# A change to a kernel

A Trainium2 kernel in raw Bass for eight cores. Each change is traced through the code before it is run; then its result is given, and at the end why.

## The inputs

From the reference program:

~~~python
kernel_name = 'mk_recurrent_d1_jaxref_2048_8c30a0'
def setup_inputs(seed: int = 0):
    np.random.seed(seed)
    _w = jnp.asarray
    def _L0_attn_setup():
        import jax, jax.numpy as jnp
        import numpy as np
        B, S, H, D = (2, 4096, 16, 128)
        HID = H * D
        C = 128
        EPS = 1e-06
        key = jax.random.key(seed)
        ks = jax.random.split(key, 9)
        sc = 0.02
        w = lambda k: jax.random.normal(k, (HID, HID), jnp.float32) * sc
        return {'x': jax.random.normal(ks[0], (B, S, HID), jnp.float32), 'Wq': w(ks[1]), 'bq': jnp.zeros((HID,), jnp.float32), 'Wk': w(ks[2]), 'bk': jnp.zeros((HID,), jnp.float32), 'Wv': w(ks[3]), 'bv': jnp.zeros((HID,), jnp.float32), 'Wo': w(ks[4]), 'bo': jnp.zeros((HID,), jnp.float32)}
    _L0_attn_in = _L0_attn_setup()
    def _L0_ffn_setup():
        import jax, jax.numpy as jnp
        import numpy as np
        EPS = 1e-05
        key = jax.random.key(seed)
        k1, k2 = jax.random.split(key)
        B, S, D_IN, D_OUT = (8, 2048, 2048, 2048)
        x = jax.random.normal(k1, (B, S, D_IN), dtype=jnp.float32)
        W = jax.random.normal(k2, (D_IN, D_OUT), dtype=jnp.float32)
        ln_w = jnp.ones((D_IN,), dtype=jnp.float32)
        ln_b = jnp.zeros((D_IN,), dtype=jnp.float32)
        return {'x': x, 'W': W, 'ln_w': ln_w, 'ln_b': ln_b}
    _L0_ffn_in = _L0_ffn_setup()
    _d = {
        "L0_attn_x": _L0_attn_in["x"],
        "L0_attn_Wq": _L0_attn_in["Wq"],
        "L0_attn_bq": _L0_attn_in["bq"],
        "L0_attn_Wk": _L0_attn_in["Wk"],
        "L0_attn_bk": _L0_attn_in["bk"],
        "L0_attn_Wv": _L0_attn_in["Wv"],
        "L0_attn_bv": _L0_attn_in["bv"],
        "L0_attn_Wo": _L0_attn_in["Wo"],
        "L0_attn_bo": _L0_attn_in["bo"],
        "L0_ffn_W": _L0_ffn_in["W"],
        "L0_ffn_ln_w": _L0_ffn_in["ln_w"],
        "L0_ffn_ln_b": _L0_ffn_in["ln_b"],
    }
    _x0 = _d["L0_attn_x"]
    _d["L0_attn_x"] = jax.random.normal(jax.random.fold_in(jax.random.key(seed), 1), (8, 4096, 2048), dtype=_x0.dtype)
    del _x0
    return _d
~~~

## The kernel

This version passes the check below. Parts that the changes do not touch are left out, as marked.

~~~python
import numpy as np
import ml_dtypes
from contextlib import ExitStack
import concourse.bass as bass
import concourse.mybir as mybir
from concourse.bass_utils import run_bass_kernel_spmd
F32 = mybir.dt.float32
BF16 = mybir.dt.bfloat16
AF = mybir.ActivationFunctionType
ALU = mybir.AluOpType
AX = mybir.AxisListType.X
S = 4096
D = 2048
H = 16
T = 1024
NP = S // T
NT = D // 128
MT = T // 128
EPS_LN = 1e-5
EPS_AT = 1e-6
N_CORES = 8
NG = 160
QK0 = 32
# ... lines 24 to 29 stand in the diff
TERN_AT = {tern_slot(hb): hb for hb in range(32)}
C_AT = {tern_slot(8 * n + 7) + 2: n for n in range(4)}
B_AT = {tern_slot(8 * n + 7) + 3: n for n in range(4)}
def abs_step(a):
# ... lines 34 to 40 stand in the diff
    n, m = divmod(i - FO0, 16)
    return n, m % 8, m >= 8
def turn_of_banks():
    turn = []
    for g in range(NP * NG):
        turn.append(("g", g))
        t = g - QK0
        if t == SCALE_SLOT:
            turn.append(("scale", 0))
        if t in C_AT:
            turn.append(("c", C_AT[t]))
        if t in B_AT:
            turn.append(("b", B_AT[t]))
# ... lines 54 to 59 stand in the diff
    hh, r = divmod(t, 4)
    def head(h, s):
        return (h, s) if 0 <= h < H else None
    if r == 0:
        return head(hh - 2, 1), head(hh - 1, 0), None
    if r == 1:
        return None, None, head(hh - 1, 0)
    if r == 2:
        return head(hh - 1, 0), head(hh - 1, 1), None
    return None, None, head(hh - 1, 1)
def build_nc():
    nc = bass.Bass("TRN2", target_bir_lowering=False, dynamic_dma_scratch_size=8192)
    x_in = nc.dram_tensor("x", [S, D], F32, kind="ExternalInput")
    y_out = nc.dram_tensor("y", [S, D], F32, kind="ExternalOutput")
    wv_in = nc.dram_tensor("w_v", [4, 128, 8192], F32, kind="ExternalInput")
    wqk_in = nc.dram_tensor("w_qk", [8, 128, 8192], F32, kind="ExternalInput")
    wo_in = nc.dram_tensor("w_o", [4, 128, 8192], F32, kind="ExternalInput")
    wf_in = nc.dram_tensor("w_f", [4, 128, 8192], F32, kind="ExternalInput")
    bq_in = nc.dram_tensor("b_q", [128, NT], F32, kind="ExternalInput")
    bk_in = nc.dram_tensor("b_k", [128, NT], F32, kind="ExternalInput")
    bv_in = nc.dram_tensor("b_v", [128, D], F32, kind="ExternalInput")
    bo_in = nc.dram_tensor("b_o", [128, D], F32, kind="ExternalInput")
    lnw_in = nc.dram_tensor("lnw", [128, NT], F32, kind="ExternalInput")
    lnb_in = nc.dram_tensor("lnb", [128, NT], F32, kind="ExternalInput")
    identb_in = nc.dram_tensor("identb", [128, 128], BF16, kind="ExternalInput")
    maskb_in = nc.dram_tensor("maskb", [128, 128], BF16, kind="ExternalInput")
    wscf = nc.dram_tensor("wscf", [4, 128, 8192], BF16, kind="Internal")
    with ExitStack() as ctx:
        e_ = ctx.enter_context
# ... lines 89 to 95 stand in the diff
        xy = [sb(f"xy{i}", [128, 512], F32) for i in range(4)]
        identb = sb("identb_s", [128, 128], BF16)
        maskb = sb("maskb_s", [128, 128], BF16)
        ones_b = sb("ones_b", [128, 128], BF16)
        ones_f = sb("ones_f", [128, 128], F32)
        bq = sb("bq", [128, NT], F32)
# ... lines 102 to 108 stand in the diff
        mv = [sb(f"mv{i}", [128, 2], F32) for i in range(2)]
# ... lines 110 to 116 stand in the diff
        thr = sb("thr", [128, 2], F32)
        with ExitStack() as cx:
            ee = [sb(f"ee{i}", [128, 512], F32, cx) for i in range(2)]
            er = [sb(f"er{i}", [128, 512], F32, cx) for i in range(2)]
        with ExitStack() as cx:
            tf = [sb(f"tf{i}", [128, 512], F32, cx) for i in range(2)]
            to = [sb(f"to{i}", [128, 512], F32, cx) for i in range(2)]
            with ExitStack() as cy:
                qh = [sb(f"qh{i}", [128, T], BF16, cy) for i in range(2)]
# ... lines 126 to 152 stand in the diff
            return e_(nc.semaphore(name))
        s_id = sem("id")
        s_ini = sem("ini")
        s_w = [[sem(f"w{i}_{j}") for j in range(4)] for i in range(3)]
        s_x = [sem(f"x{i}") for i in range(4)]
        s_xt = [sem(f"xt{i}") for i in range(2)]
# ... lines 159 to 164 stand in the diff
        s_scl = sem("scl")
        s_tr = sem("tr")
        s_cmm = sem("cmm")
        s_bmm = sem("bmm")
# ... lines 169 to 175 stand in the diff
        s_silu = sem("silu")
        s_abs = sem("abs")
        s_wp = sem("wp")
# ... lines 179 to 186 stand in the diff
        s_r2 = sem("r2")
        s_vseq = sem("vseq")
        s_vini = sem("vini")
        s_lnb = sem("lnb")
        s_kq = sem("kq")
        s_vev = sem("vev")
        s_fev = sem("fev")
        s_oev = sem("oev")
# ... lines 195 to 203 stand in the diff
        s_bn = sem("bn")
        s_xn = sem("xn")
        s_ter = sem("ter")
        s_wsum = sem("wsum")
        s_thr = sem("thr")
        INI_ALL = 5 * 16
        def xbuf(p):
# ... lines 211 to 216 stand in the diff
        @block.sync
        def _(sync):
            def load_first(m):
                if m >= 4:
                    sync.wait_ge(s_xn, m - 3)
                sync.dma_start(out=xfirst[m % 4][:, :],
                               in_=x_in[m * 128:(m + 1) * 128, :]
                               ).then_inc(s_x[m % 4], 16)
# ... lines 225 to 230 stand in the diff
                               ).then_inc(s_x[g % 2], 16)
            def transpose_x(g):
                p, m = divmod(g, MT)
                if m == 0:
# ... lines 235 to 241 stand in the diff
                k = p * 8 + e
                if 2 <= e < 6:
                    sync.wait_ge(s_vev, p * 32 + (e - 1) * 8)
                elif e >= 6:
                    sync.wait_ge(s_oev, p * 32 + (e - 5) * 8)
                elif p > 0:
                    sync.wait_ge(s_oev, (p - 1) * 32 + (e + 3) * 8)
                src = (bv_in, bo_in)[e // 4]
                n = e % 4
                sync.dma_start(
# ... lines 252 to 257 stand in the diff
                    sync.wait_ge(s_xn, MT)
                elif k < 18:
                    sync.wait_ge(s_abs, k - 1)
                else:
                    sync.wait_ge(s_wst[k % 2], 16 * ((k - 16) // 2))
                sync.dma_start(out=stg[k % 2][:, :],
                               in_=wf_in[n, :, q * D:(q + 1) * D]
                               ).then_inc(s_stg[k % 2], 16)
            def store_piece(b):
                n, q = divmod(b, 4)
                sync.wait_ge(s_wp, 2 * b + 2)
                sync.dma_start(out=wscf[n, :, q * D:(q + 1) * D],
                               in_=wpr[b % 2][:, 0:D]
                               ).then_inc(s_wst[b % 2], 16)
            def load_xr(p, n, m):
# ... lines 273 to 275 left out
                g = p * MT + m
# ... lines 277 to 279 left out
            def ternary(i):
                t = i - QK0
                if i == 13:
                    sync.wait_ge(s_mm, 12)
# ... lines 284 to 300 left out
            load_bias(0, 1)
            for m in range(4, MT):
                load_first(m)
            for p in range(NP):
                for i in range(NG):
                    if p == 0:
# ... lines 307 to 312 stand in the diff
                    if not o and m < 4:
                        load_xr(p, n, m)
                    if o and 2 <= m < 6:
                        load_xr(p, n, m + 2)
                    if i + 5 in LN_AT[p]:
                        load_x(LN_AT[p][i + 5])
# ... lines 319 to 326 left out
        def _(gpsimd):
            def load_chunk(c):
                p, ci = divmod(c, NCHUNK)
                sl = c % 3
                if c >= 3:
                    gpsimd.wait_ge(s_mm, 8 * (c - 2))
# ... lines 333 to 344 left out
                for j in range(4):
                    gpsimd.dma_start(out=ring[sl][:, j * D:(j + 1) * D],
                                     in_=src[:, j * D:(j + 1) * D]
                                     ).then_inc(s_w[sl][j], 16)
            def store_y(k):
                pn, m = divmod(k, 8)
                p, n = divmod(pn, 4)
                g = p * MT + m
# ... lines 353 to 359 left out
            gpsimd.wait_ge(s_mm, 6)
            load_chunk(2)
            for p in range(NP):
                for i in range(NG):
# ... lines 364 to 366 left out
                    k = p * NG + i - 1
                    if k > FO0 and (k % NG == NG - 1 or i - 1 >= FO0):
                        n, m, o = of_fo(k % NG)
                        if o:
                            store_y((k // NG * 4 + n) * 8 + m)
# ... lines 372 to 375 left out
        def _(scalar):
            chain = 0
            def chained(i):
                nonlocal chain
                chain += 1
                i.then_inc(s_aseq, 1)
                scalar.wait_ge(s_aseq, chain)
            def ln_rs(g):
                i = g % 2
                p, m = divmod(g, MT)
                r2c = (p % 2) * MT + m
                scalar.wait_ge(s_bn, g + 1)
                chained(scalar.activation(lst[i][:, 0:1], mv[i][:, 1:2], AF.Ln,
                                          bias=eps_ln[:, :]))
                scalar.activation(lst[i][:, 1:2], lst[i][:, 0:1], AF.Exp, scale=-0.5
                                  ).then_inc(s_r, 1)
                chained(scalar.activation(lst[i][:, 2:3], lst[i][:, 0:1], AF.Exp,
                                          scale=-1.0))
                chained(scalar.activation(lst[i][:, 3:4], mv[i][:, 1:2], AF.Ln,
                                          bias=eps_ln[:, :], scale=lst[i][:, 2:3]))
                scalar.activation(r2[:, r2c:r2c + 1], lst[i][:, 3:4], AF.Exp,
                                  scale=-0.5).then_inc(s_r2, 1)
            def evict_qk(p, t):
                h, r = divmod(t, 4)
# ... lines 400 to 406 stand in the diff
                    scalar.wait_ge(s_yd, p * 32)
                scalar.activation(ee[j % 2][:, :], bank[:, :], AF.Exp,
# ... lines 409 to 423 stand in the diff
                elif u >= 32:
# ... lines 425 to 439 stand in the diff
                    state_rest(unit(p, *kv))
            def silu(p, n, m):
                j = (p * 4 + n) * 8 + m
                scalar.wait_ge(s_fev, j + 1)
                if j >= 8:
                    scalar.wait_ge(s_yd, j - 7)
                scalar.activation(sg[m][:, :], tf[j % 2][:, :], AF.Silu
# ... lines 447 to 451 left out
            def weigh_piece(hb):
                b = hb // 2
                scalar.wait_ge(s_ter, hb + 1)
                for i in range(2):
                    c0 = (hb % 2) * 1024 + i * 512
                    k = (2 * hb + i) % 16
                    last = scalar.activation(
                        wpr[b % 2][:, c0:c0 + 512],
                        tern[b % 4][:, c0:c0 + 512], AF.Copy, scale=lnw[:, k:k + 1])
                last.then_inc(s_wp, 1)
            def ternary(i):
                t = i - QK0
                if i in ABS_AT:
                    abs_piece(ABS_AT[i])
                if t - 1 in TERN_AT:
                    weigh_piece(TERN_AT[t - 1])
                if t in C_AT:
                    n = C_AT[t]
# ... lines 470 to 488 stand in the diff
                last.then_inc(s_xc, 1)
            scalar.dma_start(out=identb[:, :], in_=identb_in[:, :]).then_inc(s_id, 16)
            scalar.dma_start(out=maskb[:, :], in_=maskb_in[:, :]).then_inc(s_ini, 16)
            scalar.dma_start(out=bq[:, :], in_=bq_in[:, :]).then_inc(s_ini, 16)
            scalar.dma_start(out=bk[:, :], in_=bk_in[:, :]).then_inc(s_ini, 16)
            scalar.dma_start(out=lnw[:, :], in_=lnw_in[:, :]).then_inc(s_ini, 16)
            scalar.dma_start(out=lnb[:, :], in_=lnb_in[:, :]).then_inc(s_ini, 16)
            scalar.wait_ge(s_vini, 1)
            scalar.activation(first_ln[:, :], eps_ln[:, :], AF.Ln)
            ln_rs(0)
            for m in range(MT):
# ... lines 500 to 502 left out
                if 2 <= m < MT - 2:
                    ln_rs(m + 2)
            scalar.wait_ge(s_ini, INI_ALL)
            for p in range(NP):
                for i in range(NG):
                    t = i - QK0
                    if QK0 <= i < FO0:
                        evict_qk(p, t)
                    if 0 <= t <= LAST_SLOT:
                        attention(p, t)
                    if i >= FO0:
# ... lines 514 to 523 left out
        def _(vector):
            chain = 0
            def chained(i):
                nonlocal chain
                chain += 1
                i.then_inc(s_vseq, 1)
                vector.wait_ge(s_vseq, chain)
            def ln_stats(g):
                i = g % 2
                if g < MT:
                    xs = xfirst[g % 4]
                    vector.wait_ge(s_x[g % 4], 16 * (g // 4 + 1))
                else:
                    xs = xln[i]
                    vector.wait_ge(s_x[i], 16 * (2 + (g - MT) // 2 + 1))
                for j in range(4):
                    last = vector.bn_stats(bst[i][:, j * 6:(j + 1) * 6],
                                           xs[:, j * 512:(j + 1) * 512])
                chained(last)
# ... lines 543 to 545 left out
            def ln_apply(g):
                i = g % 2
                xs = xfirst[g % 4] if g < MT else xln[i]
                vector.wait_ge(s_r, g + 1)
                if g == MT:
                    vector.wait_ge(s_cb, 4)
                if 2 <= g < 2 * MT + 2:
                    vector.wait_ge(s_tr, 2 * (g - 1))
                elif g >= 2 * MT + 2:
                    vector.wait_ge(s_xt[i], 16 * ((g - 2 * MT) // 2))
                vector.tensor_scalar(xn[i][:, :], xs[:, :], mv[i][:, 0:1],
                                     lst[i][:, 1:2], ALU.subtract, ALU.mult
                                     ).then_inc(s_xn, 1)
            def evict_v(p, n, m):
                k = p * 8 + n
# ... lines 561 to 570 stand in the diff
                u = unit(p, h, s)
                j = p * 64 + t
                dst = (qh, kh)[r // 2][h % 2]
                vector.wait_ge(s_evq, j + 1)
                if u >= 4:
                    vector.wait_ge(s_a, u - 3)
                    if r < 2:
                        vector.wait_ge(s_out, u - 3)
                vector.scalar_tensor_tensor(
                    dst[:, s * 512:(s + 1) * 512], ee[j % 2][:, :], 1.0,
                    er[j % 2][:, :], ALU.min, ALU.add).then_inc(s_kq, 1)
# ... lines 582 to 586 left out
                                   ).then_inc(s_kft, 1)
            def mask(u):
                vector.wait_ge(s_a, u + 1)
                if u >= 2:
                    vector.wait_ge(s_out, u - 1)
                vector.tensor_tensor(
# ... lines 593 to 649 stand in the diff
                chained(vector.tensor_copy(part[:, :, 0], lnb[:, :]))
                chained(vector.tensor_tensor(rest[0], lnb[:, :], part[:, :, 0],
                                             ALU.subtract))
                chained(vector.tensor_copy(part[:, :, 1], rest[0]))
                chained(vector.tensor_tensor(rest[1], rest[0], part[:, :, 1],
                                             ALU.subtract))
                vector.tensor_copy(part[:, :, 2], rest[1]).then_inc(s_lnb, 1)
            def threshold():
# ... lines 658 to 664 stand in the diff
                vector.tensor_scalar(thr[:, 1:2], tot[:, 0:1], -0.5 / (D * D), None,
                                     ALU.mult).then_inc(s_thr, 1)
            def ternary(hb):
                b = hb // 2
                k = 16 + b
                c0 = (hb % 2) * 1024
                t = tern[b % 4][:, c0:c0 + 1024]
                w = stg[k % 2][:, c0:c0 + 1024]
# ... lines 673 to 677 left out
                chained(vector.tensor_scalar(t, w, thr[:, 1:2], None, ALU.is_lt))
                vector.scalar_tensor_tensor(t, w, thr[:, 0:1], t, ALU.is_gt,
                                            ALU.subtract).then_inc(s_ter, 1)
            def evict_f(p, n, m):
                j = (p * 4 + n) * 8 + m
                i = FO0 + n * 16 + m
                vector.wait_ge(s_mm, p * NG + i + 1)
                if j >= 2:
                    vector.wait_ge(s_silu, j - 1)
                if p == 0 and m == 0:
                    vector.wait_ge(s_cb, n + 1)
                if n == 0 and m == 0:
# ... lines 690 to 696 stand in the diff
                j = (p * 4 + n) * 8 + m
                i = FO0 + n * 16 + 8 + m
                k = p * 8 + 4 + n
                vector.wait_ge(s_mm, p * NG + i + 1)
                if m == 0:
                    vector.wait_ge(s_br[k % 2], 16 * (k // 2 + 1))
# ... lines 703 to 709 stand in the diff
                chained(vector.tensor_tensor(to[j % 2][:, :], to[j % 2][:, :],
                                             sg[m][:, :], ALU.mult))
                vector.wait_ge(s_xr[j % 4], 16 * (j // 4 + 1))
# ... lines 713 to 722 stand in the diff
            ln_stats(1)
            ln_apply(1)
            ln_stats(2)
            ln_apply(2)
            ln_stats(3)
            for p in range(NP):
                for i in range(NG):
                    t = i - QK0
                    if p == 0 and i + 4 < MT:
                        ln_stats(i + 4)
                    if p == 0 and i + 3 < MT:
                        ln_apply(i + 3)
# ... lines 735 to 740 stand in the diff
                        attention(p, t)
                    if QK0 <= i < FO0:
                        finish_qk(p, t)
                    if i >= FO0:
                        n, m, o = of_fo(i)
                        if o:
# ... lines 747 to 755 left out
                            ternary(TERN_AT[t])
                    if i in LN_AT[p]:
                        ln_stats(LN_AT[p][i])
                    if i - 1 in LN_AT[p]:
                        ln_apply(LN_AT[p][i - 1])
        @block.tensor
# ... lines 762 to 769 stand in the diff
                        tensor.wait_ge(s_c3, n + 1)
                    elif kind == "b":
                        tensor.wait_ge(s_cb, n + 1)
                    else:
                        p, i = divmod(n, NG)
                        if i < QK0:
                            tensor.wait_ge(s_vev, p * 32 + i + 1)
                        elif i < FO0:
                            tensor.wait_ge(s_evq, p * 64 + i - QK0 + 1)
                        elif (i - FO0) % 16 < 8:
                            tensor.wait_ge(
                                s_fev, p * 32 + (i - FO0) // 16 * 8 + i % 8 + 1)
# ... lines 782 to 788 stand in the diff
                bank = take_bank(("g", p * NG + i))
                for k in range(NT):
                    if p == 0 and i + 1 < MT and k == (8 if i == 0 else 4):
                        transpose_x(i + 1)
                    if i % 8 == 0 and k % 4 == 0:
                        wait_chunk(c, k // 4)
                    last = tensor.matmul(
                        bank[:, :], src(k, m), ring[c % 3][:, k * 512:(k + 1) * 512],
                        start=(k == 0), stop=(k == NT - 1))
                last.then_inc(s_mm, 1)
            def columns(p, h, r, c):
                bank = take_bank(("g", p * NG + QK0 + h * 4 + r))
                x = xbuf(p)
                base = (r // 2) * 4096 + (h % 2) * 128
                tok = (r % 2) * 512
                for k in range(NT):
                    if h % 2 == 0 and r % 2 == 0 and k % 8 == 0:
                        wait_chunk(c, r + k // 8)
                    last = tensor.matmul(
                        bank[:, :],
                        ring[c % 3][:, base + k * 256:base + k * 256 + 128],
                        x[:, k * T + tok:k * T + tok + 512],
                        start=(k == 0), stop=(k == NT - 1))
                last.then_inc(s_mm, 1)
            def scores(u, p, h, s):
# ... lines 814 to 820 stand in the diff
                                            k[:, c0:c0 + 128], identb[:, :])
                last.then_inc(s_kt, 1)
                if u > 0:
                    tensor.wait_ge(s_am, u)
                for j in range(4):
                    c0 = s * 512 + j * 128
                    last = tensor.matmul(pa[:, j * 128:(j + 1) * 128],
                                         k[:, c0:c0 + 128], q[:, c0:c0 + 128],
                                         start=True, stop=True)
                last.then_inc(s_a, 1)
# ... lines 831 to 848 stand in the diff
                if u > 0:
# ... lines 850 to 862 stand in the diff
                z, a, kv = slot_units(t)
                if z:
                    outputs(unit(p, *z), p, *z)
                if a:
                    scores(unit(p, *a), p, *a)
                if kv:
                    outer(unit(p, *kv), p, *kv)
            def ternary(t):
                if t == SCALE_SLOT:
                    bank = take_bank(("scale", 0))
                    tensor.wait_ge(s_wsum, 1)
                    tensor.matmul(bank[:, 0:1], ones_f[:, :], wsum[:, :],
                                  start=True, stop=True).then_inc(s_scl, 1)
                if t in C_AT:
                    n = C_AT[t]
                    bank = take_bank(("c", n))
                    tensor.wait_ge(s_ter, 8 * n + 8)
                    tensor.wait_ge(s_lnb, 1)
                    for k in range(NT):
                        c0 = (k % 4) * 512
                        last = tensor.matmul(bank[0:3, :], lnb3[:, k * 3:(k + 1) * 3],
                                             tern[k // 4][:, c0:c0 + 512],
                                             start=(k == 0), stop=(k == NT - 1))
                    last.then_inc(s_cmm, 1)
                if t in B_AT:
                    n = B_AT[t]
                    bank = take_bank(("b", n))
                    tensor.wait_ge(s_c3, n + 1)
                    tensor.matmul(bank[:, :], ones_f[0:3, :], c3[0:3, :],
                                  start=True, stop=True).then_inc(s_bmm, 1)
            def transpose_x(m):
# ... lines 894 to 896 left out
                for half in range(2):
                    bank = ptr[(2 * m + half) % 4]
                    for k in range(8):
                        c0 = (half * 8 + k) * 128
                        last = tensor.transpose(bank[:, k * 128:(k + 1) * 128],
                                                xn[m % 2][:, c0:c0 + 128],
                                                identb[:, :])
                    last.then_inc(s_tr, 1)
            tensor.wait_ge(s_vini, 1)
            tensor.wait_ge(s_id, 16)
            transpose_x(0)
            for p in range(NP):
                def xtile(k, m):
# ... lines 910 to 916 stand in the diff
                    c = p * NCHUNK + i // 8
                    if i < MT:
                        if p == 0:
                            tensor.wait_ge(s_xc, i + 1)
                        elif p == 1:
                            tensor.wait_ge(s_xc, MT + i + 1)
                        else:
                            g = (p - 2) * MT + i
                            tensor.wait_ge(s_xt[g % 2], 16 * (g // 2 + 1))
# ... lines 926 to 932 stand in the diff
                        columns(p, t // 4, t % 4, c)
                    elif of_fo(i)[2]:
                        rows(p, i, c, otile, i % 8)
                    else:
                        rows(p, i, c, xtile, i % 8)
                    if 0 <= t <= LAST_SLOT:
# ... lines 939 to 949 left out
def kernel(L0_attn_x, L0_attn_Wq, L0_attn_bq, L0_attn_Wk, L0_attn_bk,
# ... lines 951 to 954 left out
    def colmajor16(v):
        return np.ascontiguousarray(
            np.asarray(v, dtype=np.float32).reshape(NT, 128).T)
    def tiles(w, width):
        w = np.asarray(w, dtype=np.float32).reshape(NT, 128, D // width, width)
        return np.ascontiguousarray(w.transpose(2, 1, 0, 3)).reshape(
            D // width, 128, NT * width)
    def row(v):
        return np.ascontiguousarray(np.tile(
            np.asarray(v, dtype=np.float32).reshape(1, D), (128, 1)))
# ... lines 965 to 980 left out
    for b in range(N_CORES):
        m = dict(common)
        m["x"] = np.ascontiguousarray(x[b])
        in_maps.append(m)
# ... lines 985 to 987 left out
~~~

## The check

Each version is built for the chip and then run in the instruction-level simulator with its race detector on. The run must end, and the outputs must be finite and agree with the reference within bounds. A version can fail by a data race, a semaphore race, a deadlock, NaN or inf, wrong values, a read of memory that it has not written, or a refusal by the build. The simulator fills memory that was never written with NaN and refuses most reads of bytes that still belong to an earlier tile.

## Change 1, to the kernel above

~~~diff
--- before.py
+++ after.py
@@ -24,6 +24,10 @@
 FO0 = 96
 NCHUNK = 20
 LAST_SLOT = 68
+NB = 3
+VP = 258
+VM = H // 2 * VP
+HC = 129
 SCALE_SLOT = 18
 def tern_slot(hb):
     return 21 + 2 * hb
@@ -34,7 +38,7 @@
     return 16 + 2 * a if a < 8 else QK0 + 2 * (a - 8) + 1
 ABS_AT = {abs_step(a): a for a in range(16)}
 def ln_step(p, m):
-    return 122 + 4 * m if p == 0 else 104 + 6 * m
+    return 122 + 4 * m if p == 0 else 108 + 6 * m
 LN_AT = [{ln_step(p, m): (p + 1) * MT + m for m in range(MT)} if p + 1 < NP else {}
          for p in range(NP)]
 def of_fo(i):
@@ -54,6 +58,8 @@
     return turn
 TURN = turn_of_banks()
 PLACE = {what: k for k, what in enumerate(TURN)}
+def v_ones_col(h):
+    return h // 2 * VP + h % 2 * 129
 def unit(p, h, s):
     return (p * H + h) * 2 + s
 def slot_units(t):
@@ -89,7 +95,7 @@
         def sb(name, shape, dt, cx=None):
             return (cx or ctx).enter_context(nc.sbuf_tensor(name, shape, dt))
         ring = [sb(f"ring{i}", [128, 8192], BF16) for i in range(3)]
-        state = sb("state", [128, D], F32)
+        state = sb("state", [128, H * HC], F32)
         c_b = sb("c_b", [128, D], F32)
         sg = [sb(f"sg{i}", [128, 512], BF16) for i in range(8)]
         brow = [sb(f"brow{i}", [128, 512], F32) for i in range(2)]
@@ -102,7 +108,7 @@
         bk = sb("bk", [128, NT], F32)
         lnw = sb("lnw_s", [128, NT], F32)
         lnb = sb("lnb_s", [128, NT], F32)
-        kc = sb("kc", [128, H], F32)
+        zi = [sb(f"zi{i}", [128, 4], F32) for i in range(2)]
         lnb3 = sb("lnb3", [128, 3 * NT], BF16)
         lnr = sb("lnr", [128, 2 * NT], F32)
         bst = [sb(f"bst{i}", [128, 24], F32) for i in range(2)]
@@ -110,7 +116,6 @@
         lst = [sb(f"lst{i}", [128, 4], F32) for i in range(2)]
         r2 = sb("r2", [128, 2 * MT], F32)
         eps_ln = sb("eps_ln", [128, 1], F32)
-        eps_at = sb("eps_at", [128, 1], F32)
         wstat = sb("wstat", [128, 16], F32)
         wsum = sb("wsum", [128, 1], F32)
         first_ln = sb("first_ln", [128, 1], F32)
@@ -126,27 +131,26 @@
                 kh = [sb(f"kh{i}", [128, T], BF16, cy) for i in range(2)]
                 ktok = [sb(f"ktok{i}", [128, 512], BF16, cy) for i in range(2)]
                 am = [sb(f"am{i}", [128, 512], BF16, cy) for i in range(2)]
-                cum = sb("cum", [128, 512], F32, cy)
-                prod = sb("prod", [128, 512], BF16, cy)
-                rz = sb("rz", [128, 512], F32, cy)
-                ch = sb("ch", [128, 384], F32, cy)
-                kvb = [sb(f"kvb{i}", [128, 512], BF16, cy) for i in range(2)]
+                otok = [sb(f"otok{i}", [128, 512], BF16, cy) for i in range(4)]
+                ch = sb("ch", [128, 3 * HC], F32, cy)
+                kvb = [sb(f"kvb{i}", [128, 4 * HC], BF16, cy) for i in range(2)]
                 c3 = sb("c3", [128, 512], F32, cy)
             with ExitStack() as cy:
                 xln = [sb(f"xln{i}", [128, D], F32, cy) for i in range(2)]
                 xn = [sb(f"xn{i}", [128, D], BF16, cy) for i in range(2)]
-                big = [sb(f"big{i}", [128, NT * T], BF16, cy) for i in range(2)]
+                big = [sb(f"big{i}", [128, MT * VM], BF16, cy) for i in range(2)]
                 with ExitStack() as cz:
                     stg = [sb(f"stg{i}", [128, D], F32, cz) for i in range(2)]
                     tern = [sb(f"tern{i}", [128, D], BF16, cz) for i in range(4)]
                 with ExitStack() as cz:
                     wpr = [sb(f"wpr{i}", [128, 2 * D], BF16, cz) for i in range(2)]
-                big.append(sb("big2", [128, NT * T], BF16, cy))
+                big.append(sb("big2", [128, MT * VM], BF16, cy))
                 xfirst = xln + stg
-        pj = [e_(nc.psum_tensor(f"pj{i}", [128, 512], F32)) for i in range(4)]
+        pj = [e_(nc.psum_tensor(f"pj{i}", [128, 512], F32)) for i in range(NB)]
         px = [e_(nc.psum_tensor(f"px{i}", [128, 512], F32)) for i in range(2)]
         pa = e_(nc.psum_tensor("pa", [128, 512], F32))
         po = e_(nc.psum_tensor("po", [128, 512], F32))
+        pz = e_(nc.psum_tensor("pz", [128, 512], F32))
         pxt = [t.ap().bitcast(BF16) for t in px]
         ptr = pxt + [t.ap().bitcast(BF16) for t in (pa, po)]
         def sem(name):
@@ -159,6 +163,7 @@
         s_xr = [sem(f"xr{i}") for i in range(4)]
         s_ys = [sem(f"ys{i}") for i in range(4)]
         s_br = [sem(f"br{i}") for i in range(2)]
+        s_ot = [sem(f"ot{i}") for i in range(4)]
         s_stg = [sem(f"stg{i}") for i in range(2)]
         s_wst = [sem(f"wst{i}") for i in range(2)]
         s_mm = sem("mm")
@@ -169,7 +174,6 @@
         s_kt = sem("kt")
         s_a = sem("a")
         s_kv = sem("kv")
-        s_z = sem("z")
         s_out = sem("out")
         s_aseq = sem("aseq")
         s_evq = sem("evq")
@@ -179,8 +183,6 @@
         s_xc = sem("xc")
         s_c3 = sem("c3")
         s_cb = sem("cb")
-        s_lnz = sem("lnz")
-        s_rz = sem("rz")
         s_s0 = sem("s0")
         s_s13 = sem("s13")
         s_r = sem("r")
@@ -195,9 +197,6 @@
         s_yd = sem("yd")
         s_kft = sem("kft")
         s_am = sem("am")
-        s_scan = sem("scan")
-        s_kc = sem("kc")
-        s_prod = sem("prod")
         s_ch = sem("ch")
         s_st = sem("st")
         s_nrm = sem("nrm")
@@ -211,6 +210,17 @@
             return big[(2 * p) % 3]
         def vbuf(p):
             return big[(2 * p + 1) % 3]
+        def outs(p, h, s):
+            return bass.AP(vbuf(p), s * 4 * VM + h * 128,
+                           [[MT * VM, 128], [VM, 4], [1, 128]])
+        def kv_out(u, j):
+            if j < 3:
+                return px[u % 2][:, j * HC:(j + 1) * HC]
+            return pz[:, u % 2 * HC:(u % 2 + 1) * HC]
+        def o_out(j):
+            if j < 3:
+                return po[:, j * HC:(j + 1) * HC]
+            return pz[:, 2 * HC:3 * HC]
         def blocks(ap):
             return ap.rearrange("p (j c) -> p j c", c=128)
         block = e_(nc.Block())
@@ -225,6 +235,8 @@
             def load_x(g):
                 if g % MT == 0:
                     sync.wait_ge(s_nrm, g // MT * 32)
+                    for b in range(4):
+                        sync.wait_ge(s_ot[b], 16 * 8 * (g // MT))
                 sync.wait_ge(s_xn, g - 1)
                 sync.dma_start(out=xln[g % 2][:, :],
                                in_=x_in[g * 128:(g + 1) * 128, :]
@@ -235,7 +247,7 @@
                     sync.wait_ge(s_mm, (p - 1) * NG)
                 sync.wait_ge(s_xn, g + 1)
                 sync.dma_start_transpose(
-                    out=xbuf(p)[:, :].rearrange(
+                    out=xbuf(p)[:, 0:NT * T].rearrange(
                         "p (i t) -> p i t", t=T)[:, :, m * 128:(m + 1) * 128],
                     in_=xn[g % 2][:, :]).then_inc(s_xt[g % 2], 16)
             def load_bias(p, e):
@@ -252,6 +264,10 @@
                     out=brow[k % 2][:, :],
                     in_=src[:, n * 512:(n + 1) * 512]
                     ).then_inc(s_br[k % 2], 16)
+            def transpose_out(u, p, h, s):
+                sync.wait_ge(s_nrm, u + 1)
+                sync.dma_start_transpose(out=outs(p, h, s), in_=otok[u % 4][:, :]
+                                         ).then_inc(s_ot[u % 4], 16)
             def load_piece(k):
                 n, q = divmod(k % 16, 4)
                 if k < 2:
@@ -307,6 +323,10 @@
                         ternary(i)
                     if i in (8, 16, 24, 32):
                         load_bias(p, i // 8 + 1)
+                    if QK0 <= i <= QK0 + LAST_SLOT:
+                        z = slot_units(i - QK0)[0]
+                        if z:
+                            transpose_out(unit(p, *z), p, *z)
                     if i < FO0:
                         continue
                     n, m, o = of_fo(i)
@@ -400,7 +420,7 @@
                 j = p * 64 + t
                 b = (bq, bk)[r // 2]
                 scalar.wait_ge(s_mm, p * NG + QK0 + t + 1)
-                bank = pj[PLACE["g", p * NG + QK0 + t] % 4]
+                bank = pj[PLACE["g", p * NG + QK0 + t] % NB]
                 if j >= 2:
                     scalar.wait_ge(s_kq, j - 1)
                 if p > 0 and t < 2:
@@ -409,15 +429,6 @@
                                   bias=b[:, h:h + 1])
                 scalar.activation(er[j % 2][:, :], bank[:, :], AF.Relu,
                                   bias=b[:, h:h + 1]).then_inc(s_evq, 1)
-            def recip_z(u):
-                scalar.wait_ge(s_z, u + 1)
-                if u > 0:
-                    scalar.wait_ge(s_nrm, u)
-                scalar.activation(rz[:, :], px[u % 2][:, :], AF.Ln,
-                                  bias=eps_at[:, :]).then_inc(s_lnz, 1)
-                scalar.wait_ge(s_lnz, u + 1)
-                scalar.activation(rz[:, :], rz[:, :], AF.Exp, scale=-1.0
-                                  ).then_inc(s_rz, 1)
             def state_first(u, h):
                 if u % 2 == 1:
                     scalar.wait_ge(s_st, u)
@@ -425,15 +436,13 @@
                     scalar.wait_ge(s_st, u - 30)
                 if u >= 2:
                     scalar.wait_ge(s_out, u - 1)
-                scalar.copy(kvb[u % 2][:, 0:128], state[:, h * 128:(h + 1) * 128]
+                scalar.copy(kvb[u % 2][:, 0:HC], state[:, h * HC:(h + 1) * HC]
                             ).then_inc(s_s0, 1)
             def state_rest(u):
                 scalar.wait_ge(s_ch, u + 1)
-                scalar.copy(kvb[u % 2][:, 128:512], ch[:, :]).then_inc(s_s13, 1)
+                scalar.copy(kvb[u % 2][:, HC:4 * HC], ch[:, :]).then_inc(s_s13, 1)
             def attention(p, t):
-                z, a, kv = slot_units(t)
-                if z:
-                    recip_z(unit(p, *z))
+                _, a, kv = slot_units(t)
                 if a:
                     state_first(unit(p, *a), a[0])
                 if kv:
@@ -470,19 +479,19 @@
                     scalar.wait_ge(s_cmm, n + 1)
                     if n > 0:
                         scalar.wait_ge(s_bmm, n)
-                    scalar.copy(c3[0:3, :], pj[PLACE["c", n] % 4][0:3, :]
+                    scalar.copy(c3[0:3, :], pj[PLACE["c", n] % NB][0:3, :]
                                 ).then_inc(s_c3, 1)
                 if t in B_AT:
                     n = B_AT[t]
                     scalar.wait_ge(s_bmm, n + 1)
                     scalar.copy(c_b[:, n * 512:(n + 1) * 512],
-                                pj[PLACE["b", n] % 4][:, :]).then_inc(s_cb, 1)
+                                pj[PLACE["b", n] % NB][:, :]).then_inc(s_cb, 1)
             def copy_x(m):
                 p = m // MT
                 for half in range(2):
                     scalar.wait_ge(s_tr, 2 * m + half + 1)
                     last = scalar.copy(
-                        xbuf(p)[:, :].rearrange("p (i t) -> p i t", t=T)[
+                        xbuf(p)[:, 0:NT * T].rearrange("p (i t) -> p i t", t=T)[
                             :, half * 8:half * 8 + 8,
                             m % MT * 128:(m % MT + 1) * 128],
                         blocks(ptr[(2 * m + half) % 4][:, :]))
@@ -561,10 +570,16 @@
                 vector.wait_ge(s_mm, p * NG + n * 8 + m + 1)
                 if m == 0:
                     vector.wait_ge(s_br[k % 2], 16 * (k // 2 + 1))
-                c0 = m * D + n * 512
-                vector.tensor_tensor(vbuf(p)[:, c0:c0 + 512],
-                                     pj[PLACE["g", p * NG + n * 8 + m] % 4][:, :],
-                                     brow[k % 2][:, :], ALU.add).then_inc(s_vev, 1)
+                dst = bass.AP(vbuf(p), m * VM + n * 2 * VP,
+                              [[MT * VM, 128], [VP, 2], [130, 2], [1, 128]])
+                def heads(ap):
+                    return ap.rearrange("p (a b c) -> p a b c", b=2, c=128)
+                vector.tensor_tensor(dst, heads(pj[PLACE["g", p * NG + n * 8 + m] % NB][:, :]),
+                                     heads(brow[k % 2][:, :]), ALU.add).then_inc(s_vev, 1)
+            def ones_v(p):
+                vector.wait_ge(s_mm, p * NG + 1)
+                vector.memset(bass.AP(vbuf(p), 128,
+                                      [[MT * VM, 128], [VM, MT], [VP, H // 2], [1, 2]]), 1.0)
             def finish_qk(p, t):
                 h, r = divmod(t, 4)
                 s = r % 2
@@ -593,57 +608,47 @@
                     blocks(am[u % 2][:, :]), blocks(pa[:, :]),
                     maskb[:, :].unsqueeze(1).broadcast_to([128, 4, 128]),
                     ALU.mult).then_inc(s_am, 1)
-            def sum_k(u, p, h, s):
-                k = kh[h % 2][:, s * 512:(s + 1) * 512]
-                vector.wait_ge(s_kq, p * 64 + h * 4 + 2 + s + 1)
-                if u > 0:
-                    vector.wait_ge(s_kc, u)
-                vector.tensor_tensor_scan(cum[:, :], k, k, kc[:, h:h + 1],
-                                          ALU.add, ALU.bypass).then_inc(s_scan, 1)
-            def q_sum_k(u, h, s):
-                vector.wait_ge(s_scan, u + 1)
-                if u > 0:
-                    vector.wait_ge(s_z, u)
-                vector.tensor_tensor(prod[:, :], cum[:, :],
-                                     qh[h % 2][:, s * 512:(s + 1) * 512], ALU.mult
-                                     ).then_inc(s_prod, 1)
-                vector.tensor_copy(kc[:, h:h + 1], cum[:, 511:512]).then_inc(s_kc, 1)
             def states(u, h):
-                st = state[:, h * 128:(h + 1) * 128]
-                kv = px[u % 2]
+                st = state[:, h * HC:(h + 1) * HC]
                 vector.wait_ge(s_kv, u + 1)
                 if u > 0:
                     vector.wait_ge(s_s13, u)
                     vector.wait_ge(s_st, u)
-                chained(vector.tensor_tensor(ch[:, 0:128], st, kv[:, 0:128], ALU.add))
-                chained(vector.tensor_tensor(ch[:, 128:256], ch[:, 0:128],
-                                             kv[:, 128:256], ALU.add))
-                vector.tensor_tensor(ch[:, 256:384], ch[:, 128:256], kv[:, 256:384],
-                                     ALU.add).then_inc(s_ch, 1)
+                chained(vector.tensor_tensor(ch[:, 0:HC], st, kv_out(u, 0), ALU.add))
+                chained(vector.tensor_tensor(ch[:, HC:2 * HC], ch[:, 0:HC],
+                                             kv_out(u, 1), ALU.add))
+                vector.tensor_tensor(ch[:, 2 * HC:3 * HC], ch[:, HC:2 * HC],
+                                     kv_out(u, 2), ALU.add).then_inc(s_ch, 1)
                 vector.wait_ge(s_ch, u + 1)
                 vector.wait_ge(s_s0, u + 1)
-                vector.tensor_tensor(st, ch[:, 256:384], kv[:, 384:512], ALU.add
+                vector.tensor_tensor(st, ch[:, 2 * HC:3 * HC], kv_out(u, 3), ALU.add
                                      ).then_inc(s_st, 1)
-            def normalise(u, p, h, s):
+            def normalise(u, h):
+                zc, vc = (128, 0) if h % 2 == 0 else (0, 1)
+                first = po[:, 0:3 * HC].rearrange("p (j c) -> p j c", c=HC)
+                z, r = zi[0], zi[1]
                 vector.wait_ge(s_out, u + 1)
-                vector.wait_ge(s_rz, u + 1)
+                vector.tensor_scalar(z[:, 0:3], first[:, :, zc], EPS_AT, None, ALU.add)
+                chained(vector.tensor_scalar(z[:, 3:4], o_out(3)[:, zc:zc + 1], EPS_AT,
+                                             None, ALU.add))
+                chained(vector.reciprocal(r[:, :], z[:, :]))
+                if u >= 4:
+                    vector.wait_ge(s_ot[u % 4], 16 * (u // 4))
                 vector.tensor_tensor(
-                    bass.AP(vbuf(p), s * 4 * D + h * 128,
-                            [[NT * T, 128], [D, 4], [1, 128]]),
-                    blocks(po[:, :]), blocks(rz[:, :]), ALU.mult).then_inc(s_nrm, 1)
+                    blocks(otok[u % 4][:, 0:384]), first[:, :, vc:vc + 128],
+                    r[:, 0:3].unsqueeze(2).broadcast_to([128, 3, 128]), ALU.mult)
+                vector.tensor_scalar(otok[u % 4][:, 384:512], o_out(3)[:, vc:vc + 128],
+                                     r[:, 3:4], None, ALU.mult).then_inc(s_nrm, 1)
             def attention(p, t):
                 z, a, kv = slot_units(t)
+                if z:
+                    normalise(unit(p, *z), z[0])
                 if a:
                     u = unit(p, *a)
                     k_tokens(u)
                     mask(u)
-                    sum_k(u, p, *a)
-                if z:
-                    normalise(unit(p, *z), p, *z)
                 if kv:
-                    u = unit(p, *kv)
-                    states(u, kv[0])
-                    q_sum_k(u, *kv)
+                    states(unit(p, *kv), kv[0])
             def split_lnb():
                 part = lnb3[:, :].rearrange("p (i c) -> p i c", c=3)
                 rest = [lnr[:, 0:NT], lnr[:, NT:2 * NT]]
@@ -658,7 +663,7 @@
                 vector.wait_ge(s_abs, 16)
                 vector.reduce_sum(wsum[:, :], wstat[:, :], axis=AX).then_inc(s_wsum, 1)
             def threshold_out():
-                tot = pj[PLACE["scale", 0] % 4]
+                tot = pj[PLACE["scale", 0] % NB]
                 vector.wait_ge(s_scl, 1)
                 vector.tensor_scalar(thr[:, 0:1], tot[:, 0:1], 0.5 / (D * D), None,
                                      ALU.mult)
@@ -690,7 +695,7 @@
                     vector.wait_ge(s_r2, (p + 1) * MT)
                 r2c = (p % 2) * MT + m
                 vector.scalar_tensor_tensor(
-                    tf[j % 2][:, :], pj[PLACE["g", p * NG + i] % 4][:, :], r2[:, r2c:r2c + 1],
+                    tf[j % 2][:, :], pj[PLACE["g", p * NG + i] % NB][:, :], r2[:, r2c:r2c + 1],
                     c_b[:, n * 512:(n + 1) * 512], ALU.mult, ALU.add
                     ).then_inc(s_fev, 1)
             def evict_o(p, n, m):
@@ -703,7 +708,7 @@
                 if j >= 2:
                     vector.wait_ge(s_yd, j - 1)
                 vector.tensor_tensor(to[j % 2][:, :],
-                                     pj[PLACE["g", p * NG + i] % 4][:, :],
+                                     pj[PLACE["g", p * NG + i] % NB][:, :],
                                      brow[k % 2][:, :], ALU.add).then_inc(s_oev, 1)
                 vector.wait_ge(s_oev, j + 1)
                 vector.wait_ge(s_silu, j + 1)
@@ -713,10 +718,8 @@
                 vector.tensor_tensor(xy[j % 4][:, :], to[j % 2][:, :], xy[j % 4][:, :],
                                      ALU.add).then_inc(s_yd, 1)
             vector.memset(eps_ln[:, :], EPS_LN)
-            vector.memset(eps_at[:, :], EPS_AT)
             vector.memset(ones_b[:, :], 1.0)
             vector.memset(ones_f[:, :], 1.0)
-            vector.memset(kc[:, :], 0.0)
             vector.memset(state[:, :], 0.0).then_inc(s_vini, 1)
             ln_stats(0)
             ln_apply(0)
@@ -735,6 +738,8 @@
                     if p == 0 and i == QK0:
                         vector.wait_ge(s_ini, INI_ALL)
                         split_lnb()
+                    if i == 0:
+                        ones_v(p)
                     if i < QK0:
                         evict_v(p, i // 8, i % 8)
                     if 0 <= t <= LAST_SLOT:
@@ -762,8 +767,8 @@
         def _(tensor):
             def take_bank(what):
                 k = PLACE[what]
-                if k >= 4:
-                    kind, n = TURN[k - 4]
+                if k >= NB:
+                    kind, n = TURN[k - NB]
                     if kind == "scale":
                         tensor.wait_ge(s_thr, 1)
                     elif kind == "c":
@@ -782,7 +787,7 @@
                         else:
                             tensor.wait_ge(
                                 s_oev, p * 32 + (i - FO0) // 16 * 8 + i % 8 + 1)
-                return pj[k % 4]
+                return pj[k % NB]
             def wait_chunk(c, j):
                 tensor.wait_ge(s_w[c % 3][j], 16 * (c // 3 + 1))
             def rows(p, i, c, src, m):
@@ -814,7 +819,7 @@
                 q, k = qh[h % 2], kh[h % 2]
                 tensor.wait_ge(s_kq, p * 64 + h * 4 + 2 + s + 1)
                 if u >= 2:
-                    tensor.wait_ge(s_lnz, u - 1)
+                    tensor.wait_ge(s_st, u - 1)
                 for j in range(4):
                     c0 = s * 512 + j * 128
                     last = tensor.transpose(pxt[u % 2][:, j * 128:(j + 1) * 128],
@@ -831,18 +836,14 @@
             def outer(u, p, h, s):
                 tensor.wait_ge(s_kft, u + 1)
                 for j in range(4):
-                    v0 = (s * 4 + j) * D + h * 128
-                    last = tensor.matmul(px[u % 2][:, j * 128:(j + 1) * 128],
+                    v0 = (s * 4 + j) * VM + v_ones_col(h)
+                    last = tensor.matmul(kv_out(u, j),
                                          ktok[u % 2][:, j * 128:(j + 1) * 128],
-                                         vbuf(p)[:, v0:v0 + 128],
+                                         vbuf(p)[:, v0:v0 + HC],
                                          start=True, stop=True)
                 last.then_inc(s_kv, 1)
             def outputs(u, p, h, s):
                 q = qh[h % 2]
-                tensor.wait_ge(s_st, u + 1)
-                tensor.wait_ge(s_prod, u + 1)
-                tensor.matmul(px[u % 2][:, :], ones_b[:, :], prod[:, :],
-                              start=True, stop=True).then_inc(s_z, 1)
                 tensor.wait_ge(s_am, u + 1)
                 tensor.wait_ge(s_s0, u + 1)
                 tensor.wait_ge(s_s13, u + 1)
@@ -850,13 +851,12 @@
                     tensor.wait_ge(s_nrm, u)
                 for j in range(4):
                     c0 = s * 512 + j * 128
-                    v0 = (s * 4 + j) * D + h * 128
-                    tensor.matmul(po[:, j * 128:(j + 1) * 128],
-                                  kvb[u % 2][:, j * 128:(j + 1) * 128],
-                                  q[:, c0:c0 + 128], start=True, stop=False)
-                    last = tensor.matmul(po[:, j * 128:(j + 1) * 128],
-                                         vbuf(p)[:, v0:v0 + 128],
-                                         am[u % 2][:, j * 128:(j + 1) * 128],
+                    v0 = (s * 4 + j) * VM + v_ones_col(h)
+                    tensor.matmul(o_out(j), q[:, c0:c0 + 128],
+                                  kvb[u % 2][:, j * HC:(j + 1) * HC],
+                                  start=True, stop=False)
+                    last = tensor.matmul(o_out(j), am[u % 2][:, j * 128:(j + 1) * 128],
+                                         vbuf(p)[:, v0:v0 + HC],
                                          start=False, stop=True)
                 last.then_inc(s_out, 1)
             def attention(p, t):
@@ -910,7 +910,7 @@
                     c0 = k * T + m * 128
                     return xbuf(p)[:, c0:c0 + 128]
                 def otile(k, m):
-                    c0 = m * D + k * 128
+                    c0 = m * VM + k * 128
                     return vbuf(p)[:, c0:c0 + 128]
                 for i in range(NG):
                     t = i - QK0
@@ -926,7 +926,11 @@
                     if i == QK0 + 4:
                         tensor.wait_ge(s_vev, (p + 1) * 32)
                     if i == FO0 + 8:
-                        tensor.wait_ge(s_nrm, (p + 1) * 32)
+                        tensor.wait_ge(s_ot[0], 16 * 8 * (p + 1))
+                        tensor.wait_ge(s_ot[2], 16 * 8 * (p + 1))
+                    if i == FO0 + 12:
+                        tensor.wait_ge(s_ot[1], 16 * 8 * (p + 1))
+                        tensor.wait_ge(s_ot[3], 16 * 8 * (p + 1))
                     if i < QK0:
                         rows(p, i, c, xtile, i % 8)
                     elif i < FO0:
~~~

### Trace

**Step 1. Hunks in order.**
- Constants: NB=3, VP=258, VM=2064, HC=129; `ln_step` for p≥1 is 108+6m. `v_ones_col` is added.
- SBUF: `state` is [128,2064]; `kc` and `eps_at` go, `zi` comes. `cum`, `prod`, `rz` go, four `otok` come; `ch` is 387 wide, `kvb` 516, `big` 16512.
- PSUM: three `pj`, new `pz`. Semaphores: `s_ot` comes; `s_z`, `s_lnz`, `s_rz`, `s_scan`, `s_kc`, `s_prod` go.
- Helpers `outs`, `kv_out`, `o_out`. Sync: `load_x` waits for `s_ot`, `transpose_out` is new.
- Scalar: `recip_z` goes, state copies are HC wide. Indices use % NB.
- Vector: `evict_v` writes padded V, `ones_v` is new, `sum_k`/`q_sum_k` go, `normalise` is rewritten and moved first.
- Tensor: `scores` waits for `s_st`; `outer` and `outputs` are HC wide; `outputs` loses its waits for `s_st` and `s_prod`; `s_ot` waits stand at FO0+8 and FO0+12.

**Step 2. Space.** Ring 49152, state 8256, c_b 8192, sg 8192, brow 4096, xy 8192, four 128-wide constants 1280, bq/bk/lnw/lnb 256, small ones 644: 88260. `tf`/`to` add 8192, `xln`/`xn` 24576, three `big` of 33024 add 99072: 220100 bytes. 224 KiB less the 8192 scratch is 221184. Rounding small tensors to 32 bytes adds about 220, so it fits under that budget.

**Step 3. Overlays.** The attention scope holds 4096+4096+2048+2048+4096+1548+2064+2048 = 22044 bytes, inside the 24576 of `xln`+`xn`, so it never reaches `big`. `otok` lies at 12288..16383, in `xln[1]`. Can a load of x overwrite it while a transpose reads it? `sync.wait_ge(s_ot[b], 16 * 8 * (g // MT))` covers 8 transposes per buffer per pass. The first load for p≥1 is at i=103; the last transpose is issued at i=100, so this wait can be met. `c3` now straddles `xn[0]` and `xn[1]`; `ln_apply(8)` waits for `s_cb` 4, after the last reader.

**Step 4. V layout.** Head h reads columns [129h, 129h+129): h=0 gives V at 0..127 and one at 128; h=1 gives one at 129 and V at 130..257. `evict_v` writes with steps 258 and 130 over 2x2x128, matching `heads(...)`. `ones_v` fills 128 and 129 of each pair for all 8 blocks. `vbuf(p)` is `xbuf(p-1)`; its last readers are pass p-1 matmuls, and `vector.wait_ge(s_mm, p * NG + 1)` follows them. The PE waits for `s_vev` (p+1)*32 at QK0+4, from instructions behind the memset in the strict-FIFO Vector queue.

**Step 5. Does the transposed output destroy live V?** `outs` for h writes [128h, 128h+128) in the blocks of half s. The next head's V starts at 129(h+1), beyond it. Head h's own V of that half was read before `s_out`, then `s_nrm`, then the DMA. Head 15 ends at 2047 of 2064. `otile` reads m*VM+k*128, the same place. Units of half 0 use `s_ot[0]` and `s_ot[2]`, awaited at FO0+8; half 1 uses 1 and 3, awaited at FO0+12. All transposes shown are on the sync queue, so no second transpose stream arises.

**Step 6. Mathematics.** `outer` gives [dk, 129], with the sum of k in the ones column. `q` as stationary and `kvb` moving gives [token, 129]; `am` as stationary adds the masked part. Even heads have z at 128, odd at 0, agreeing with `zc, vc`. `chained` orders z, reciprocal and use. Each instruction has at most one PSUM tensor input. Values hold.

**Step 7. Waits of the removed blocks.** `scores(u)` reuses `px[u%2]`: `s_st` ≥ u-1 means `states(u-2)` ended, which closes it. `qh`/`kh` reuse keeps `s_a` and `s_out`. With three banks, slot t usually needs `s_evq` of slot t-3, whose scalar work needs `finish_qk` of t-5; every PE part it needs is issued earlier. `otok` reuse at u needs the transpose of u-4, eight slots earlier. No cycle shows; part of the sync schedule is left out.

**Step 8. The shared bank `pz`.** It holds `kv_out(u,3)` at columns 0..128 or 129..257 and `o_out(3)` at 258..386: distinct bytes, one 2 KiB bank, all partitions. From `slot_units`, `outer(u)` is at slot 2u+5, `outputs(u)` at 2u+6, `outer(u+1)` at 2u+7.
- `outer(u+1)` against `normalise(u)`: `outer` waits for `s_kft` u+2 from `k_tokens(u+1)`, now behind `normalise(u)` on Vector. Ordered.
- `outer(u)` against `states(u-1)`: `k_tokens(u)` at slot 2u+4 follows `states(u-1)` at 2u+3. Ordered.
- `outputs(u)` against `states(u)`: Vector's last instruction reads `kv_out(u, 3)` and alone raises `s_st` to u+1. Which wait of `outputs(u)` covers it?

**Step 9. Following that for u=0.** Vector adds three blocks; the third increments `s_ch` to 1. Vector then passes `s_ch` and `s_s0` and reads `pz[:, 0:129]`. Independently scalar passes `scalar.wait_ge(s_ch, u + 1)`, copies `ch` and raises `s_s13` to 1. `outputs(0)` waits for `s_am` 1, `s_s0` 1, `s_s13` 1; none follows the read. Its j=3 matmul writes `pz[:, 258:387]` with `start=True`. Before it, the PE's `columns` at slot 6 takes a bank on `s_evq` for slot 3, a scalar eviction depending only on `finish_qk` of slot 1, while `states(0)` is at slot 5. Weight chunks hang on `s_mm`. Nothing orders the two.

For u=1 `s_nrm` ≥ 1 is added, but `normalise(0)` (slot 6) precedes `states(1)` (slot 7). For u=31 `s_nrm` ≥ 31 is equally early. The removed `tensor.wait_ge(s_st, u + 1)` was exactly this edge.

**Step 10. Does it count?** The Trainium skill's PSUM page says that a TensorE write and a VectorE read in one bank and quadrant collide even at disjoint columns, and asks for semaphores by bank. By duration the Vector read (about 260 ns) usually ends before the scalar copy (about 550 ns) and six matmuls, so actual overlap is unlikely. A detector working from ordering by bank objects; one working by bytes or by actual overlap does not.

**Step 11. Forecast.** Layout, values, space and progress hold on the printed lines. The one open pair is `states(u)`'s read of `pz` against `outputs(u)`'s write of `o_out(3)`, unordered from unit 0 onward. The likeliest failure is a PSUM bank conflict there, with a real chance of passing because the bytes are disjoint.

Verdict before the run: it fails with a data race (chance of passing: 42 in 100).

### Result

The version failed with a data race.

~~~text
PsumBankConflict: PSUM bank conflict (core 0): PE WRITE(pz) and the earlier DVE READ(pz) both use PSUM bank 7, partitions 0-31, and nothing orders them: the earlier instruction is DVE instruction #101 and engine PE is only synchronized with DVE instructions through #100.
Prior Instruction I-4221 : DVE TensorTensor out=[dt.float32@state_set:[[2064, 128], [1, 129]]] in=[dt.float32@ch_set+258:[[387, 128], [1, 129]], dt.float32@pz_set:[[512, 128], [1, 129]]] op=AluOpType.add  update:S[st]++1
Current Instruction I-11503 :  PE Matmult out=[dt.float32@pz_set+258:[[512, 128], [1, 129]]] in=[dt.bfloat16@kvb0_set+387:[[516, 128], [1, 129]], dt.bfloat16@qh0_set+384:[[1024, 128], [1, 128]]] start_tensor_calc=True stop_tensor_calc=False tile_size=(128, 128) tile_position=(0, 0) 
~~~

## Trying a fix

Steps 8 and 9 found this fault. The later instruction, the PE write at `pz` column 258, is the j=3 matmul of `outputs(0)`; the earlier one, the DVE add that raises `st`, is the last of `states(0)`. The PE knows DVE only through #100; the restored `s_st` wait supplies #101.

~~~diff
--- before.py
+++ after.py
@@ -845,4 +845,5 @@
             def outputs(u, p, h, s):
                 q = qh[h % 2]
+                tensor.wait_ge(s_st, u + 1)
                 tensor.wait_ge(s_am, u + 1)
                 tensor.wait_ge(s_s0, u + 1)
~~~

`s_st` reaches u+1 only when the read of `kv_out(u, 3)` is complete, so every unit's write of `o_out(3)` follows it. `states(u)` stands one slot before `outputs(u)` and needs only PE work issued earlier, so no cycle arises and no count or space changes. The other PE writes to `pz` that follow Vector reads are ordered by `s_kft` and `s_nrm`. What remains at risk is a later fault in the padded layout, the overlays or the transposes, which this early stop hid. Chance of passing: 79 in 100.

The patched version passed the check.

The run confirms that the one wait removes the conflict and that the version ends within the bounds; it was not run on a chip. The wait cures the fault: it puts each `o_out(3)` write after the last Vector read of `kv_out(u, 3)`. It gives up only the freedom of `outputs(u)` to start before that read ends, and every other part of change 1 stays.

## Why change 1 failed

The deciding rule, stated by the message and by the Trainium skill's PSUM page, is ordering by bank, even for disjoint columns. The earlier kernel had both the `s_st` wait in `outputs` and separate tensors for the two results, `px` and `po`. On a chip, simultaneous access raises `PSUM_COLLISION` and can corrupt the read. Nothing forbids it in the failing version, but the scalar copy makes overlap improbable.

The trace in hindsight. The forecast was right. Steps 8 and 9 decided it. Recounted and holding: 220100 bytes of SBUF, 22044 in the attention scope, slots 2u+5 and 2u+6, and the `s_nrm` values. One number is off, in step 10: the scalar copy at "about 550 ns". The ScalarE page's form for immediate operands gives 186 + 0.833·387, about 508 ns; the conclusion is unaffected. The result settles step 10's doubt: the checker orders by bank, not by bytes. Step 7's "No cycle shows" rested partly on left-out sync lines; the patched version, which ran to its end, supports it. No second fault showed.

To carry over. When a change places two results in the same quadrant of one PSUM bank and drops a wait, check for each TensorE write that some wait follows the last Vector or Scalar access to that bank and quadrant. A semaphore raised by an instruction before that access is too early; one raised by it, or by work ordered after its completion, is enough.
